# A change to a kernel

A Trainium2 kernel in raw Bass. Each change is traced through the code before it is run; then its result is given, and at the end why.

## The inputs

From the reference program:

~~~python
kernel_name = 'mk_adaln_attn_ffn_d1_seqx_r8_93ae92'
~~~

The reference program's inputs, by name, type and shape:

~~~text
x: float32 [128, 32, 128]
itok_B_0_2: int32 [128]
itok_B_0_63: int32 [128]
L0_cond_W1: float32 [128, 32]
L0_cond_b1: float32 [32]
L0_cond_v: float32 [32]
L0_attn_W_kv_down: float32 [128, 128]
L0_attn_W_k_up: float32 [128, 128]
L0_attn_W_v_up: float32 [128, 128]
L0_attn_W_q: float32 [128, 128]
L0_attn_W_q_rope: float32 [128, 32]
L0_attn_W_k_rope: float32 [128, 32]
L0_attn_W_o: float32 [128, 128]
L0_cond2_W: float32 [64, 128, 128]
L0_cond2_b: float32 [64, 128]
L0_ffn_gate_w: float32 [64, 128]
L0_ffn_gate_bias: float32 [64]
L0_ffn_We_gate: float32 [64, 128, 64]
L0_ffn_We_up: float32 [64, 128, 64]
L0_ffn_We_down: float32 [64, 64, 128]
L0_ffn_Ws_gate: float32 [128, 64]
L0_ffn_Ws_up: float32 [128, 64]
L0_ffn_Ws_down: float32 [64, 128]
~~~

## The kernel

This version passes the check below. Parts that the changes do not touch are left out, as marked.

~~~python
import numpy as np
import concourse.bass as bass
from concourse import mybir
from concourse.alu_op_type import AluOpType as ALU
from contextlib import ExitStack
F32 = mybir.dt.float32
F32R = mybir.dt.float32r
I32 = mybir.dt.int32
ACT = mybir.ActivationFunctionType
AX = mybir.AxisListType.X
P = 128
D = 128
SEQ = 32
NSEQ = 128
HEADS, HD = 16, 8
ROPE = 32
TOK = 512
NBLK = NSEQ * SEQ // TOK
TILES = TOK // P
SPT = P // SEQ
SPB = TOK // SEQ
CATS = 64
E, F = 64, 64
GROUPS, PER_GROUP, TOP_GROUPS, TOP_K = 8, 8, 4, 8
ROUTE_SCALE = 2.5
NPAIR = E // 2
UNITS = NPAIR + 1
# ... lines 28 to 41 left out
def shape_constants():
# ... lines 43 to 55 left out
    for i, n in enumerate((counts[0] - counts[2], counts[1] - counts[2], counts[2])):
# ... lines 57 to 66 left out
def adaln_attention_moe(nc, x_tok, x_feat, prompt, cats, cond_w, cond_b, weights, consts, gate_bias,
                        we_gate, we_up, we_down, ws_gu, ws_down, out):
    ctx = ExitStack()
    with ctx:
# ... lines 71 to 78 left out
        with ExitStack() as early:
            def sb_early(name, shape):
                return early.enter_context(nc.sbuf_tensor(name, shape, F32))
            wg_raw, wu_raw = sb_early("wg_raw", [P, UNITS, P]), sb_early("wu_raw", [P, NPAIR, P])
            wd_raw = sb_early("wd_raw", [P, UNITS, D])
            stats = sb_early("stats", [P, 8, NSEQ // SPT])
            pick = sb_early("pick", [P, 2, 2, P])
            x_early = sb_early("x_early", [P, 6, TOK])
        wg_lo, wu_lo = sb("wg_lo", [P, UNITS, P], F32R), sb("wu_lo", [P, NPAIR, P], F32R)
        wd_lo = sb("wd_lo", [P, UNITS, D], F32R)
        NH = 4
        c_hi1, c_lo1 = sb("c_hi1", [P, TOK], F32R), sb("c_lo1", [P, TOK], F32R)
        hid_hi, hid_lo = sb("hid_hi", [P, NH, TOK], F32R), sb("hid_lo", [P, NH, TOK], F32R)
        wg_hi, wu_hi = sb("wg_hi", [P, UNITS, P], F32R), sb("wu_hi", [P, NPAIR, P], F32R)
        wd_hi = sb("wd_hi", [P, UNITS, D], F32R)
        c_hi0, c_lo0 = sb("c_hi0", [P, TOK], F32R), sb("c_lo0", [P, TOK], F32R)
# ... lines 95 to 98 left out
        cat_row = sb("cat_row", [CATS, NSEQ], I32)
        cat_bias = sb("cat_bias", [P, NSEQ])
        xf = sb("xf", [P, TOK])
        s_t = sb("s_t", [P, NG, TILES * HG * SEQ])
        small = sb("small", [P, 16])
        h_feat = sb("h_feat", [P, TOK])
        q_sb = sb("q_sb", [P, TOK])
        k_blk = sb("k_blk", [P, HG, TOK])
# ... lines 107 to 110 left out
        rope_sum = sb("rope_sum", [2 * ROPE, TOK])
        k_rope = sb("k_rope", [ROPE, TOK])
# ... lines 113 to 117 left out
        x2_next = sb("x2_next", [P, TOK])
        c2_tok = att[:, :, :, :].rearrange("p t h d -> p (t h d)")
        c2 = sb("c2", [P, TOK])
# ... lines 121 to 125 left out
        cw_feat = sb("cw_feat", [2 * E, TOK // 2])
        c_hi, c_lo = [c_hi0, c_hi1], [c_lo0, c_lo1]
        NCW = 4
        cwb = sb("cwb", [P, NCW, TOK])
        hid = sb("hid", [P, NH, TOK])
        y = sb("y", [P, TOK])
        xf_in = [x_early[:, i, :] for i in range(4)] + [cwb[:, i, :] for i in range(4)]
        xt_in = [x_early[:, 4, :], x_early[:, 5, :]] + [xf[:, :]] * (NBLK - 2)
        q_first = x_early[:, 0:NG, :]
        wcat_first = wd_raw[:, NPAIR - SPB:NPAIR, :]
# ... lines 136 to 138 left out
        sel = hid[:, 0:2, :].rearrange(tiles32, l=SEQ)
        pool_act = [s_t[:, 0, :], s_t[:, 1, :], rt[:, :, :].rearrange("p a n -> p (a n)")]
        pt_i = best[:, :, :].rearrange("p a n -> p (a n)")[:, 0:NSEQ // SPT].bitcast(I32)
        cat_table = c2[0:CATS, 0:D]
        onehot = c2[0:CATS, D:D + NSEQ]
        cw_dram = nc.dram_tensor("cw_scratch", [E, NSEQ * SEQ], F32).ap()
        banks = ctx.enter_context(nc.psum_tensor("banks", [P, 8, 512], F32))
# ... lines 146 to 155 stand in the diff
                q_ps rope_ps k_ps k_again_ps q_ready rot_ready rope_summed k_ready v_ps v_ready rope_score_ps rope_mask_ready
                score_tile_ps score_read biased_tile sub_tile prob_tile probT_ps probT_ready av_ps att_ready attT_ps attT_ready
                wo_ps x2_ready c2tok_ps c2tok_ready c2_ps c2_ready gate_ps tanh_gate score_ready biased_ready cw_ready cwT_ps cwT_ready
                dve_chain c_hi_ready c_lo_ready x2_moved gate_done silu_done up_done weighted hid_ready hi_ready
                lo_ready down_done y_ready load_turn""".split():
            S[name] = sem(name)
        w_in = [sem(f"w_in{i}") for i in range(3 * (NPAIR // 8))]
# ... lines 163 to 170 left out
        def steps_in(p, b, last=False):
            if last or b is None:
                return [(p + AHEAD, b)] if b is not None and p + AHEAD < STEPS else []
            return [(p + AHEAD, b)] if p + AHEAD < STEPS else [(p + AHEAD - STEPS, b + 1)]
        def steps_behind(p, b, prev, moved, last=False):
# ... lines 176 to 183 stand in the diff
                for p in range(UNITS):
                    unit(b, p, b % 2, following, b == NBLK - 2, b > 0)
        def slot(b, p):
            return (b * UNITS + p) % NH
        def opening(blk):
            return isinstance(blk, int) and blk == 0
        def gate_bank(p):
            return A0 if p == LENT else U[0] if p == NPAIR else G[p % 2]
        def up_bank(p):
            return A2 if p == LENT else U[p % 2]
        def wait(eng, name, value):
            if not (isinstance(value, int) and value <= 0):
                eng.wait_ge(S[name], value)
# ... lines 197 to 203 stand in the diff
        ROUTE_FULL = {22: [0], 23: [2], 24: [4], 25: [6, 7], 26: [9], 27: [11], 28: [13], 29: [15]}
        ROUTE_HALF = {23: 1, 24: 3, 25: 5, 26: 8, 27: 10, 28: 12, 29: 14}
        WARM_BLANK = 8
        WARM = {12: 1, 13: 1, 14: 1, 15: 1}
        def half_tile(i):
            k, m = divmod(i, 3)
            part = slice(4 * k, 4 * k + 4)
            return tuple(a[:, part, :].rearrange("p a b -> p (a b)")
                         for a in ((wg_hi, wg_lo, wg_raw), (wu_hi, wu_lo, wu_raw), (wd_hi, wd_lo, wd_raw))[m])
        def weight_pair(k, m):
            raw = (wg_raw, wu_raw, wd_raw)[m][:, 8 * k:8 * k + 8, :].rearrange("p a b -> p (a b)")
            return raw, (we_gate, we_up, we_down)[m][:, bass.ts(k, 2 * TOK)]
        block = ctx.enter_context(nc.Block())
        @block.sync
        def _(sp):
            cond = W_COLS["kvT"][0]
            sp.dma_start(w[:, 0:cond], weights[:, 0:cond]).then_inc(S["cond_in"], 16)
            sp.dma_start(xf_in[0], x_feat[:, bass.ts(0, TOK)]).then_inc(S["x_in0"], 16)
# ... lines 222 to 230 stand in the diff
                sp.dma_start(*weight_pair(k, m)).then_inc(w_in[3 * k + m], 16)
            def token_load(i, name):
                sp.dma_start(xt_in[i].rearrange("p (t d) -> p t d", d=D), x_tok[:, bass.ts(i, TILES), :])\
                    .then_inc(S[name], 16)
            kinds = []
            def attention_loads(p, blk):
                if p == 0:
                    wait(sp, "x2_ready", blk)
                    if blk >= 2:
                        sp.wait_ge(S["pooled_ps"], blk + 1)
                    sp.sem_inc(S["load_turn"], 1)
                    sp.dma_start(xf[:, :], x_feat[:, bass.ds(blk * TOK, TOK)]).then_inc(S["res_in"], 16)
                elif p == 7 and blk >= 2:
                    sp.wait_ge(S["rope_summed"], blk + 1)
                    sp.dma_start(k_rope[:, :], rope_sum[ROPE:2 * ROPE, :]).then_inc(S["krope_in"], 16)
                elif p in range(9, 13):
                    if p == 9:
                        kinds.clear()
                    for s in range(4 * (p - 9), 4 * (p - 9) + 4):
                        kinds.append(sp.value_load(cat_row[0:1, bass.ds(blk * SPB + s, 1)], min_val=0, max_val=CATS - 1))
                elif p in range(13, 17):
                    if p == 13 and not opening(blk):
                        sp.wait_ge(S["score_tile_ps"], blk * TILES + TILES)
                    for s in range(4 * (p - 13), 4 * (p - 13) + 4):
                        sp.dma_start((wcat_first if opening(blk) else wcat)[:, s, :], cond_w[bass.ds(kinds[s] * D, D), :]).then_inc(S["wcat_in"], 16)
                elif p == 21 and 0 < blk < NBLK - 1:
                    sp.wait_ge(S["x2_ready"], blk + 1)
                    sp.sem_inc(S["load_turn"], 1)
                    token_load(blk + 1, "xt_in")
# ... lines 260 to 276 stand in the diff
            for p in range(AHEAD):
                attention_loads(p, 1)
            def unit_loads(b, p, par, following, last, prev):
                for step, blk in steps_in(p, following, last):
                    attention_loads(step, blk)
                if p < NPAIR and (prev or p >= 2):
                    if not prev and 2 + NCW <= p < 4 + NCW:
                        sp.wait_ge(S["hid_ready"], p - NCW + 1)
                    else:
                        sp.wait_ge(S["weighted"], b * NPAIR + (NPAIR + p - NCW + 1))
                    if p == (0 if prev else 2):
                        sp.sem_inc(S["load_turn"], 1)
                        sp.wait_ge(S["c2tok_ps"], b + 1)
                        sp.wait_ge(S["cw_stored"], (b + 1) * 32)
                    sp.sem_inc(S["load_turn"], 1)
                    src = cw_dram[2 * p:2 * p + 2, bass.ds(b * TOK, TOK)].unsqueeze(0).to_broadcast([F, 2, TOK])
                    sp.dma_start(cwb[:, p % NCW, :], src).then_inc(cwb_in[p % NCW], 16)
            pipeline(unit_loads)
            sp.wait_ge(S["y_free"], 16 * NBLK + 16)
        @block.scalar
        def _(act):
            def turned_probs(t, blk):
# ... lines 299 to 301 left out
                nc.scalar.copy(pt_sb[:, t % 2, :], ((U[0], A1)[t % 2] if opening(blk) else A1)[:, :]).then_inc(S["probT_ready"], 1)
            def key_masks(heads, blk):
                act.wait_ge(S["k_again_ps" if opening(blk) else "k_ps"], 1 if opening(blk) else blk + 1)
                wait(act, "score_tile_ps", blk * TILES)
                for h in heads:
                    nc.scalar.mul(k_blk[:, h, :], (G[1] if opening(blk) else A1)[:, :], C["head_of_group"][:, h:h + 1]).then_inc(S["k_ready"], 1)
            def pooled_out(i):
# ... lines 309 to 313 left out
                nc.scalar.copy(h_feat[:, :], (A0 if i == 0 else G[1] if i == 1 else A1)[:, :]).then_inc(S["pooled_ready"], 1)
            def attention_step(p, blk):
                if 1 <= p < 5:
                    if p == 1:
# ... lines 318 to 321 left out
                        else:
                            last = nc.scalar.copy(q_sb[:, :], A2[:, :])
# ... lines 324 to 326 left out
                elif 5 <= p < 9:
# ... lines 328 to 330 left out
                    for r in range(HG):
                        src = A0[32 * s:32 * s + 32, :].rearrange("p (t c r d) -> p t c r d", t=TILES, c=NG, r=HG)
                        dst = v_blk[32 * r:32 * r + 32, :, s, :, r * VC:r * VC + HD]
                        last = nc.scalar.copy(dst, src[:, :, :, r, :])
# ... lines 335 to 352 left out
                elif p == 17:
                    act.wait_ge(S["attT_ps"], blk + 1)
                    nc.scalar.copy((y if opening(blk) else att_feat)[:, :], A1[:, :]).then_inc(S["attT_ready"], 1)
                elif p == 19:
                    act.wait_ge(S["c2tok_ps"], blk + 1)
                    nc.scalar.copy(c2_tok, A1[:, :]).then_inc(S["c2tok_ready"], 1)
# ... lines 359 to 368 left out
                elif p == CWT:
                    act.wait_ge(S["cwT_ps"], blk + 1)
                    wait(act, "cw_stored", blk * 32)
                    nc.scalar.copy(cw_feat[:, :], (Y if opening(blk) else A0)[:, 0:TOK // 2]).then_inc(S["cwT_ready"], 1)
                elif p == CWT + 1:
                    dst = cw_dram[:, bass.ds(blk * TOK, TOK)].rearrange("e (u two n) -> e u two n", two=2, n=P)
# ... lines 375 to 378 left out
            def round_input(blk, par):
                if not opening(blk):
                    act.wait_ge(S["gate_done"], (blk - 1) * UNITS + 1)
                act.wait_ge(S["c2_ready"], blk + 1)
                nc.scalar.copy(c_hi[par][:, :], c2[:, :]).then_inc(S["c_hi_ready"], 1)
            def split(i):
                if i < NSPLIT:
                    act.wait_ge(w_in[3 * (i // 6) + i % 3], 16)
# ... lines 387 to 395 stand in the diff
            nc.scalar.activation(small[:, :], small[:, :], ACT.Tanh).then_inc(S["blank"], 1)
            def pool_hidden(g):
                act.wait_ge(S["hidden_ps"], g + 1)
                n = P * (POOLED[g][1] - POOLED[g][0])
                nc.scalar.activation(pool_act[g][:, 0:n], (A0, G[0], U[1])[g][:, 0:n], ACT.Tanh, bias=W["b1"])\
                    .then_inc(S["tanh_done"], 1)
            def pool_exp(g):
                act.wait_ge(S["pool_sub"], g + 1)
                part = pool_p[:, TILES * POOLED[g][0]:TILES * POOLED[g][1], :]
                nc.scalar.activation(part, part, ACT.Exp).then_inc(S["pool_exp"], 1)
# ... lines 406 to 410 left out
            pool_exp(0)
            act.wait_ge(S["proj_in"], 16)
            act.wait_ge(S["fold_ps"], 1)
            nc.scalar.copy(k_w[:, :], A2[:, 0:D])
            nc.scalar.copy(v_w[:, :], A2[:, D:2 * D])
            for i in range(2):
                nc.scalar.copy(rope_w[:, 2 * ROPE * i:2 * ROPE * i + ROPE], W["qr"][:, bass.ts(i, ROPE)])
                last = nc.scalar.copy(rope_w[:, 2 * ROPE * i + ROPE:2 * ROPE * (i + 1)],
                                      A2[:, 2 * D + ROPE * i:2 * D + ROPE * (i + 1)])
# ... lines 420 to 434 stand in the diff
                    act.wait_ge(S["cat_ps"], 1)
# ... lines 436 to 449 stand in the diff
                split(i)
            def silu(b, p):
                act.wait_ge(S["gate_done"], b * UNITS + p + 1)
                if p < NPAIR:
                    dst = hid[:, p, :] if b == 0 and p < 4 else gate_bank(p)[:, :]
                    nc.scalar.activation(dst, gate_bank(p)[:, :], ACT.Silu).then_inc(S["silu_done"], 1)
                else:
                    act.wait_ge(S["lo_ready"], b * UNITS + p - NH + 1)
                    nc.scalar.activation(hid[0:F, slot(b, p), :], gate_bank(p)[0:F, :], ACT.Silu)\
                        .then_inc(S["silu_done"], 1)
            def rounded(b, p):
                act.wait_ge(S["hid_ready"], b * UNITS + p + 1)
                n = P if p < NPAIR else F
                nc.scalar.copy(hid_hi[0:n, slot(b, p), :], hid[0:n, slot(b, p), :]).then_inc(S["hi_ready"], 1)
            def unit(b, p, par, following, last, prev):
# ... lines 465 to 469 left out
                if p == 1 and not prev:
                    silu(b, 2)
                    silu(b, 3)
                    attention_step(CWT, 0)
                    attention_step(CWT + 1, 0)
                if first and p == 3:
                    attention_step(p + AHEAD, 1)
                    steps = []
                if not lent:
                    if p > 0:
                        rounded(b, p - 1)
                    elif prev:
                        rounded(b - 1, UNITS - 1)
                for step, blk in steps:
                    attention_step(step, blk)
# ... lines 485 to 488 left out
                if p == Y_STORED and prev:
                    act.wait_ge(S["y_ready"], b + 1)
                    act.dma_start(out[:, bass.ds(b * TOK - TOK, TOK)], y[:, :]).then_inc(S["y_free"], 16)
                if not prev and p in SPLITS:
                    split(SPLITS[p])
                if p == X2_MOVED:
                    act.wait_ge(S["y_free"], b * 16 + 16)
                    nc.scalar.copy(y[:, :], x2_next[:, :]).then_inc(S["x2_moved"], 1)
            pipeline(unit)
            rounded(NBLK - 1, UNITS - 1)
            act.wait_ge(S["y_ready"], NBLK + 1)
            act.dma_start(out[:, bass.ts(NBLK - 1, TOK)], y[:, :]).then_inc(S["y_free"], 16)
        @block.gpsimd
        def _(pool):
# ... lines 503 to 505 left out
            def attention_step(p, blk):
                if 6 <= p < 10:
                    t = p - 6
                    pool.wait_ge(S["biased_tile"], blk * TILES + t + 1)
                    s = s_t[:, t, :].rearrange("p (h k) -> p h k", k=SEQ)
                    nc.gpsimd.tensor_sub(s, s, head_max[:, t, :].unsqueeze(2).to_broadcast([P, TILES * HG, SEQ]))\
                        .then_inc(S["sub_tile"], 1)
                elif p == 20:
                    pool.wait_ge(S["score_ready"], blk + 1)
                    nc.gpsimd.tensor_add(biased[:, :, :], score[:, :, :],
                                         gbias[:, :].unsqueeze(1).to_broadcast([P, TILES, E])).then_inc(S["biased_ready"], 1)
            def split(i):
                pool.wait_ge(S["split_hi"], i + 1)
                if i < NSPLIT:
                    hi, lo, raw = half_tile(i)
                    nc.gpsimd.tensor_sub(lo, raw, hi.bitcast(F32)).then_inc(S["split_lo"], 1)
                else:
                    nc.gpsimd.tensor_sub(wg_lo[:, NPAIR, :], wg_raw[:, NPAIR, :], wg_hi[:, NPAIR, :].bitcast(F32))
                    nc.gpsimd.tensor_sub(wd_lo[0:F, NPAIR, :], wd_raw[0:F, NPAIR, :],
                                         wd_hi[0:F, NPAIR, :].bitcast(F32)).then_inc(S["split_lo"], 1)
# ... lines 526 to 534 left out
            for u in range(2):
                for i in range(2):
                    pair = C["ident"][:, E * i + 2 * u:E * i + 2 * u + 2].unsqueeze(1).to_broadcast([P, F, 2])
                    last = nc.gpsimd.tensor_copy(pick[:, u, i, :].rearrange("p (f two) -> p f two", two=2), pair)
            last.then_inc(S["pick_ready"], 1)
            rope_add(0)
# ... lines 541 to 547 stand in the diff
            pool.wait_ge(S["cw_ready"], 1)
            for i in range(7, BEFORE_UNITS):
                split(i)
# ... lines 551 to 557 stand in the diff
                for step, blk in steps_behind(p, following, prev, TWO_TILES, last):
                    if step == 1:
                        rope_add(blk)
                    attention_step(step, blk)
            pipeline(unit)
        @block.vector
        def _(dve):
# ... lines 565 to 569 left out
            def rotate(blk):
                ps = G[0] if blk == 1 else A0
                dve.wait_ge(S["rope_ps"], blk + 1)
                for i in range(2):
                    rows = slice(2 * ROPE * i, 2 * ROPE * (i + 1))
                    last = nc.vector.tensor_mul(
                        rot[:, i, :].rearrange("p (s t) -> p s t", t=SEQ),
                        ps[rows, :].rearrange("p (s t) -> p s t", t=SEQ),
                        C["rotary"][rows].unsqueeze(1).to_broadcast([2 * ROPE, SPB, SEQ]))
# ... lines 579 to 584 left out
            def attention_step(p, blk):
                if p == 0:
                    steps[0] = 0
                elif 1 <= p < 5:
# ... lines 589 to 593 left out
                    if h < 2 or blk >= 2:
                        nc.vector.tensor_scalar(k_blk[:, h, :], A1[:, :], C["head_of_group"][:, h:h + 1], None, ALU.mult)\
                            .then_inc(S["k_ready"], 1)
                elif p == 5:
                    dve.wait_ge(S["rope_score_ps"], blk + 1)
                    nc.vector.tensor_add(rope_mask[:, :, :], A2[:, 0:TILES * SEQ].rearrange("p (t k) -> p t k", k=SEQ),
                                         C["causal"].unsqueeze(1).to_broadcast([P, TILES, SEQ]))\
                        .then_inc(S["rope_mask_ready"], 1)
                elif 6 <= p < 10:
# ... lines 603 to 605 left out
                    dve.wait_ge(S["score_tile_ps"], blk * TILES + t + 1)
                    if opening(blk):
                        s = s_t[:, t, :].rearrange("p (h k) -> p h k", k=SEQ)
                        ps = first_scores[t].rearrange("p (h k) -> p h k", k=SEQ)
                        bias = rope_mask[:, t, :].unsqueeze(1).to_broadcast([P, HEADS, SEQ])
                    else:
                        s = s_t[:, t, :].rearrange("p (t h k) -> p t h k", h=HG, k=SEQ)
                        ps = (A2, A1)[t % 2][:, :].rearrange("p (t h k) -> p t h k", h=HG, k=SEQ)
                        bias = rope_mask[:, :, :].unsqueeze(2).to_broadcast([P, TILES, HG, SEQ])
                    nc.vector.tensor_add(s, ps, bias).then_inc(S["score_read"], 1)
# ... lines 616 to 618 left out
                elif 13 <= p < 17:
# ... lines 620 to 625 left out
                    nc.vector.tensor_mul(att[:, t, :, :], ps[:, :, 0:HD],
                                         rden[:, t, :].unsqueeze(2).to_broadcast([P, HEADS, HD]))\
                        .then_inc(S["att_ready"], 1)
                elif p == 18:
                    wait(dve, "x2_moved", blk)
                    dve.wait_ge(S["res_in"], 16 * blk + 16)
                    dve.wait_ge(S["wo_ps"], blk + 1)
                    nc.vector.tensor_add(x2_next[:, :], A0[:, :], xf[:, :]).then_inc(S["x2_ready"], 1)
                elif p == 20:
                    dve.wait_ge(S["c2_ps"], blk + 1)
                    nc.vector.tensor_add(c2[:, :].rearrange("p (s t) -> p s t", t=SEQ),
                                         A0[:, :].rearrange("p (s t) -> p s t", t=SEQ),
                                         cat_bias[:, bass.ds(blk * SPB, SPB)].unsqueeze(2).to_broadcast([P, SPB, SEQ]))\
# ... lines 639 to 647 left out
            rest = rt[:, 0, :].rearrange("p (t e) -> p t e", e=E)
# ... lines 649 to 661 left out
            def routing(step, blk):
# ... lines 663 to 688 left out
                elif step == 10:
                    last = nc.vector.tensor_add(flat, flat, group_left.unsqueeze(2).to_broadcast([P, TG, PER_GROUP]))
# ... lines 691 to 693 left out
                elif step == 12:
                    for t in range(TILES):
                        last = nc.vector.match_replace(rest[:, t, :], best[:, t, :], biased[:, t, :], TAKEN)
# ... lines 697 to 700 left out
                elif step == 14:
                    last = nc.vector.tensor_reduce(small[:, 0:TILES], rest, AX, ALU.add)
                elif step == 15:
# ... lines 704 to 706 left out
                    nc.vector.tensor_mul(cw[:, :, :], rest, small[:, 4:4 + TILES].unsqueeze(2)
                                         .to_broadcast([P, TILES, E])).then_inc(S["cw_ready"], 1)
# ... lines 709 to 715 left out
            def setup(ins):
                pool_steps[0] += 1
                ins.then_inc(S["pool_chain"], 1)
                dve.wait_ge(S["pool_chain"], pool_steps[0])
# ... lines 720 to 724 left out
            def over_row(a, g):
                return tiles_of(a, g).unsqueeze(2).to_broadcast([P, TILES * (POOLED[g][1] - POOLED[g][0]), SEQ])
            def select(first, last):
                n = TILES * (last - first)
                return nc.vector.tensor_tensor(
                    sel[:, TILES * first:TILES * last, :], C["side"].unsqueeze(1).to_broadcast([P, n, SEQ]),
                    target[:, TILES * first:TILES * last].unsqueeze(2).to_broadcast([P, n, SEQ]), ALU.is_equal)
            def pool_scores(g):
# ... lines 733 to 735 left out
                setup(nc.vector.scalar_tensor_tensor(
                    part, tiles_of(sel, g), MASKED, (A1, U[0], U[0])[g][:, 0:n].rearrange("p (n l) -> p n l", l=SEQ),
# ... lines 738 to 740 left out
            def pool_weights(g):
                part = tiles_of(pool_p, g)
                dve.wait_ge(S["pool_exp"], g + 1)
# ... lines 744 to 748 left out
            def spread_part(i, s):
# ... lines 750 to 752 left out
                nc.vector.transpose(pool_pt[rows, :, s, :], pool_p[rows, bass.ts(i, TILES), :]).then_inc(S["pool_spread"], 1)
# ... lines 754 to 757 left out
            dve.sem_inc(S["weighted"], NPAIR)
            setup(nc.vector.memset(vrep[:, :, :], 0.0))
            dve.wait_ge(S["cond_in"], 16)
            for t in range(TILES):
                rows = slice(SEQ * t, SEQ * t + SEQ)
                last = nc.vector.tensor_copy(vrep[rows, t, :], W["vcol"][rows].to_broadcast([SEQ, SEQ]))
            last.then_inc(S["vrep_ready"], 1)
# ... lines 765 to 770 left out
            setup(select(0, 1))
            pool_scores(0)
            setup(nc.vector.tensor_scalar(count[0], is_kind[0], C["count"][:, 0:1], C["count"][:, 2:3], ALU.mult, ALU.add))
            setup(nc.vector.scalar_tensor_tensor(count[1], is_kind[1], C["count"][:, 1:2], count[0], ALU.mult, ALU.add))
# ... lines 775 to 781 stand in the diff
            def rest_of_input(blk, par):
                dve.wait_ge(S["c_hi_ready"], blk + 1)
                nc.vector.tensor_sub(c_lo[par][:, :], c2[:, :], c_hi[par][:, :].bitcast(F32)).then_inc(S["c_lo_ready"], 1)
            rotate(0)
            for p in range(UNITS):
                attention_half_step(p, 0)
# ... lines 788 to 798 stand in the diff
                    rest_of_input(0, 0)
                    dve.wait_ge(S["rot_ready"], 2)
                    dve.wait_ge(S["rope_score_ps"], 1)
                    nc.vector.tensor_add(rope_sum[:, :], rot[:, 0, :], rot[:, 1, :]).then_inc(S["rope_summed"], 1)
                    keys_moved(1)
            attention_step(0, 1)
            attention_step(5, 1)
            def total(blk):
                dve.wait_ge(S["down_done"], blk * UNITS + UNITS)
                dve.wait_ge(S["x2_moved"], blk + 1)
                nc.vector.tensor_add(y[:, :], Y[:, :], y[:, :]).then_inc(S["y_ready"], 1)
            def gate_up(p):
                dve.wait_ge(S["silu_done"], p + 1)
                dve.wait_ge(S["up_done"], p + 1)
                nc.vector.tensor_mul(hid[:, p, :], hid[:, p, :], U[p % 2]).then_inc(S["weighted"], 1)
            def unit(b, p, par, following, last, prev):
                now = steps_behind(p, following, prev, TWO_TILES, last)
# ... lines 816 to 818 left out
                dve.wait_ge(S["silu_done"], b * UNITS + p + 1)
                if p < NPAIR and not first:
                    loaded = b * NPAIR // NCW + p // NCW + 1 - (1 if p % NCW < 2 else 0)
                    dve.wait_ge(cwb_in[p % NCW], 16 * loaded)
                    if b * UNITS + p >= NH:
                        dve.wait_ge(S["lo_ready"], b * UNITS + p - NH + 1)
                    nc.vector.tensor_mul(hid[:, slot(b, p), :], gate_bank(p)[:, :], cwb[:, p % NCW, :])\
# ... lines 826 to 828 left out
                if p < NPAIR:
                    dve.wait_ge(S["up_done"], b * NPAIR + p + 1)
                    dve.wait_ge(S["weighted"], (b + 1) * NPAIR + p + 1)
                else:
                    dve.wait_ge(S["down_done"], b * UNITS + p - NH + 1)
                n, up = (P, up_bank(p)[:, :]) if p < NPAIR else (F, gate_bank(p)[F:2 * F, :])
                if first and p < 2:
                    dve.wait_ge(S["cwb_ps"], p + 1)
                    up = first_bank[p]
# ... lines 838 to 840 left out
                nc.vector.tensor_mul(hid[0:n, slot(b, p), :], hid[0:n, slot(b, p), :], up).then_inc(S["hid_ready"], 1)
# ... lines 842 to 846 left out
                for step, blk in now:
                    if step == 0:
                        rotate(blk)
                    attention_step(step, blk)
                    if step == LOW:
# ... lines 852 to 857 stand in the diff
        def _(pe):
            def mm(dst, lhsT, rhs, **k):
                k.setdefault("start", True)
                k.setdefault("stop", True)
                return nc.tensor.matmul(dst, lhsT, rhs, **k)
            def first_products(blk):
# ... lines 864 to 868 left out
                mm(A0[:, :], rope_w[:, :], h_feat[:, :]).then_inc(S["rope_ps"], 1)
                mm(A2[:, :], W["q"], h_feat[:, :]).then_inc(S["q_ps"], 1)
                mm(A1[:, :], k_w[:, :], h_feat[:, :]).then_inc(S["k_ps"], 1)
                if opening(blk):
                    mm(G[1][:, :], k_w[:, :], h_feat[:, :]).then_inc(S["k_again_ps"], 1)
            def value_products(blk):
                pe.wait_ge(S["rot_ready"], blk + 1)
                for t in range(TILES):
                    last = mm(A0[:, bass.ts(t, P)], h_feat[:, bass.ts(t, P)], v_w[:, :])
                last.then_inc(S["v_ps"], 1)
            def attention_step(p, blk):
# ... lines 880 to 884 left out
                elif p == 5:
# ... lines 886 to 892 left out
                    for s in range(SPB):
                        t, r = divmod(s, SPT)
                        last = mm(A2[32 * r:32 * r + 32, bass.ts(t, SEQ)], rope_sum[0:ROPE, bass.ts(s, SEQ)],
                                  k_rope[:, bass.ts(s, SEQ)])
                    last.then_inc(S["rope_score_ps"], 1)
                elif p == 6 and opening(blk):
# ... lines 899 to 901 left out
                    for t in range(TILES):
                        for g in range(NG):
                            for r in range(SPT):
                                tok = bass.ts(t * SPT + r, SEQ)
                                last = mm(first_scores[t][32 * r:32 * r + 32, bass.ts(g, P)], q_first[:, g, tok], k_blk[:, :, tok])
                        last.then_inc(S["score_tile_ps"], 1)
                elif p in (6, 8) and not opening(blk):
                    pair = (p - 6, p - 5)
# ... lines 910 to 917 stand in the diff
                        t, r = divmod(s, SPT)
                        for g in pair:
                            rows = slice(32 * g, 32 * g + 32)
                            last = mm((A2, A1)[g % 2][32 * r:32 * r + 32, bass.ts(t, P)], q_sb[rows, bass.ts(s, SEQ)],
                                      k_blk[rows, :, bass.ts(s, SEQ)], tile_position=(32 * g, 32 * r))
                    last.then_inc(S["score_tile_ps"], 2)
                if 12 <= p < 16:
# ... lines 925 to 934 left out
                    for g in range(NG):
                        probs = s_t[:, t, bass.ts(g, P)] if opening(blk) else s_t[:, g, bass.ts(t, P)]
                        last = nc.tensor.transpose(((U[0], A1)[t % 2] if opening(blk) else A1)[:, bass.ts(g, P)], probs, C["ident"])
                    last.then_inc(S["probT_ps"], 1)
                if 13 <= p < 17:
                    t = p - 13
                    pe.wait_ge(S["probT_ready"], blk * TILES + t + 1)
                    if t == 0:
                        if opening(blk):
                            pe.wait_ge(S["v_ready"], TILES)
                        else:
                            pe.wait_ge(S["weighted"], blk * NPAIR + LENT + 1)
                    elif t == 1 and opening(blk):
                        pe.wait_ge(S["biased_tile"], 1)
                    elif t == 1:
                        pe.wait_ge(S["hid_ready"], (blk - 1) * UNITS + LENT + 1)
                    elif t >= 2:
                        pe.wait_ge(S["att_ready"], blk * TILES + t - 1)
                    for g in range(NG):
                        for r in range(SPT):
                            last = mm((A0, A2)[t % 2][32 * r:32 * r + 32, bass.ts(g, HG * VC)],
                                      pt_sb[:, t % 2, g * P + 32 * r:g * P + 32 * r + 32], v_blk[:, t, r, g, :])
                    last.then_inc(S["av_ps"], 1)
                elif p == 17:
                    pe.wait_ge(S["att_ready"], blk * TILES + TILES)
                    for t in range(TILES):
                        last = nc.tensor.transpose(A1[:, bass.ts(t, P)], att[:, t, :, :].rearrange("p h d -> p (h d)"),
                                                   C["ident"])
                    last.then_inc(S["attT_ps"], 1)
                elif p == 18:
                    pe.wait_ge(S["attT_ready"], blk + 1)
                    mm(A0[:, :], W["o"], (y if opening(blk) else att_feat)[:, :]).then_inc(S["wo_ps"], 1)
                elif p == 19:
                    pe.wait_ge(S["x2_ready"], blk + 1)
                    pe.wait_ge(S["wcat_in"], blk * (16 * SPB) + 16 * SPB)
                    for s in range(SPB):
                        t, r = divmod(s, SPT)
                        last = mm(A1[32 * r:32 * r + 32, bass.ts(t, D)], x2_next[:, bass.ts(s, SEQ)],
# ... lines 973 to 979 left out
                elif p == 21:
                    pe.wait_ge(S["c2_ready"], blk + 1)
                    for t in range(TILES):
                        last = mm(A2[:, bass.ts(t, E)], c2[:, bass.ts(t, P)], W["gate"])
# ... lines 984 to 986 left out
                elif p == CWT:
                    pe.wait_ge(S["cw_ready"], blk + 1)
                    for t in range(0, TILES, 2):
                        last = nc.tensor.transpose((Y if opening(blk) else A0)[:, bass.ts(t // 2, P)], cw[:, t:t + 2, :].rearrange("p t e -> p (t e)"),
# ... lines 991 to 993 left out
            for _ in range(WARM_BLANK):
                mm(U[1][:, 0:P], pool_pt[:, 0, :, :].rearrange("p s j -> p (s j)"), pool_pt[:, 0, :, :].rearrange("p s j -> p (s j)"))
            def warm(n, dst=U[1]):
                for _ in range(n):
                    mm(dst[:, 0:P], C["ident"], C["ident"])
            def pool_hidden(g):
                first, last = POOLED[g]
                pe.wait_ge(S[f"x_in{g}"], 16 * (last - first))
                for i in range(first, last):
                    for t in range(TILES):
                        ins = mm((A0, G[0], U[1])[g][32 * t:32 * t + 32, bass.ts(i - first, P)], W["w1"],
                                 xf_in[i][:, bass.ts(t, P)])
                ins.then_inc(S["hidden_ps"], 1)
            def pool_scores(g):
                n = POOLED[g][1] - POOLED[g][0]
                pe.wait_ge(S["tanh_done"], g + 1)
                dst = (A1, U[0], U[0])[g][:, 0:P * n].rearrange("p (i t l) -> p i t l", t=TILES, l=SEQ)
                hidden = pool_act[g][:, 0:P * n].rearrange("p (i n) -> p i n", n=P)
                for t in range(TILES):
                    for s in range(SPT):
                        last = mm(dst[32 * s:32 * s + 32, :, t, :], vrep[:, t, :], hidden[:, :, bass.ts(s, SEQ)])
                last.then_inc(S["score_ps"], 1)
            def pool_out(i):
                pe.wait_ge(S["pool_spread"], SPT * (i + 1))
# ... lines 1018 to 1025 left out
                dst = A0 if i == 0 else G[1] if i == 1 else A1
                for t in range(TILES):
                    last = mm(dst[:, bass.ts(t, P)], xt_in[i][:, bass.ts(t, D)], pool_pt[:, t, :, :].rearrange("p s j -> p (s j)"))
# ... lines 1029 to 1032 left out
            warm(2)
            pe.wait_ge(S["vrep_ready"], 1)
# ... lines 1035 to 1037 left out
            mm(A2[:, 0:width], W["kvT"], w[:, first:first + width]).then_inc(S["fold_ps"], 1)
            warm(5)
            pool_hidden(1)
            warm(2)
# ... lines 1042 to 1044 left out
            for p in range(CWT):
                if p == 1:
                    pool_scores(1)
                attention_step(p, 0)
                if p == 6:
                    pool_hidden(2)
                elif p == 16:
# ... lines 1052 to 1061 stand in the diff
                    mm(A1[:, :], k_w[:, :], h_feat[:, :]).then_inc(S["k_ps"], 1)
                    pe.wait_ge(S["tanh_gate"], 1)
                    mm(A2[:, :], W["q"], h_feat[:, :]).then_inc(S["q_ps"], 1)
                if p >= 9:
# ... lines 1066 to 1077 stand in the diff
                    last.then_inc(S["cwb_ps"], 1)
            def three(dst, w_hi, w_lo, m_hi, m_lo, first, final):
                mm(dst, w_hi, m_hi, start=first, stop=False)
# ... lines 1081 to 1087 stand in the diff
                if p == 0:
# ... lines 1089 to 1096 stand in the diff
                if p == LENT:
                    if following is not None:
# ... lines 1099 to 1106 stand in the diff
                    .then_inc(S["gate_done"], 1)
            def up(b, p, par, following, prev):
                if p == LENT:
                    if following is not None:
                        pe.wait_ge(S["score_read"], following * TILES + TILES - 1)
                elif b == 0 and p in (2, 3, 4, 5):
                    pe.wait_ge(S["weighted"], NPAIR + p - 1)
                elif p >= 2:
                    pe.wait_ge(S["hid_ready"], b * UNITS + (p - 3 if p == LENT + 2 else p - 1))
                elif p == 0 and prev:
                    pe.wait_ge(S["hid_ready"], b * UNITS)
                three(up_bank(p)[:, :], wu_hi[:, p, :], wu_lo[:, p, :], c_hi[par][:, :], c_lo[par][:, :], True, True)\
                    .then_inc(S["up_done"], 1)
            def unit(b, p, par, following, last, prev):
# ... lines 1121 to 1130 left out
                elif prev:
                    down(b - 1, UNITS + p - NH)
                if p < NPAIR and not ahead:
                    up(b, p, par, following, prev)
                steps = steps_behind(p, following, prev, SECOND_ROUND, last)
# ... lines 1136 to 1138 left out
                elif not prev and p == 1:
                    attention_step(5, 1)
# ... lines 1141 to 1145 left out
                for step, blk in steps:
                    attention_step(step, blk)
            pe.sem_inc(S["y_ready"], 1)
            pipeline(unit)
            for p in range(UNITS - NH, UNITS):
                down(NBLK - 1, p)
def kernel(x, itok_B_0_2, itok_B_0_63, L0_cond_W1, L0_cond_b1, L0_cond_v, L0_attn_W_kv_down, L0_attn_W_k_up,
# ... lines 1153 to 1160 left out
    def experts_in(a):
        a = np.asarray(a).reshape(NPAIR, 2, D, F)
        return np.ascontiguousarray(np.transpose(a, (2, 0, 3, 1)).reshape(D, E * F))
    def experts_out(a):
        a = np.asarray(a).reshape(NPAIR, 2, F, D)
        return np.ascontiguousarray(np.transpose(a, (2, 1, 0, 3)).reshape(2 * F, NPAIR * D))
    tokens = np.asarray(x).reshape(NSEQ * SEQ, D)
    arrays = {
        "x_tok": tokens.reshape(NBLK * TILES, P, D).transpose(1, 0, 2),
        "x_feat": tokens.T,
        "prompt": np.repeat(np.asarray(itok_B_0_2).reshape(NSEQ // SPT, SPT).T, SEQ, axis=0),
        "cats": np.asarray(itok_B_0_63).reshape(1, NSEQ),
        "cond_w": np.asarray(L0_cond2_W).reshape(CATS * D, D),
# ... lines 1174 to 1184 left out
        "ws_down": np.asarray(L0_ffn_Ws_down),
# ... lines 1186 to 1192 left out
    result = nc.dram_tensor("out_feat", (D, NSEQ * SEQ), F32, kind="ExternalOutput").ap()
    adaln_attention_moe(nc, *args, result)
    got = run_bass_kernel_spmd(nc, [feeds], core_ids=[0]).results[0]["out_feat"]
    return np.ascontiguousarray(got.T.reshape(NSEQ, SEQ, D))
~~~

## The check

Each version is built for the chip and then run in the instruction-level simulator with its race detector on. The run must end, and the outputs must be finite and agree with the reference within bounds. A version can fail by a data race, a semaphore race, a deadlock, NaN or inf, wrong values, a read of memory that it has not written, or a refusal by the build. The simulator fills memory that was never written with NaN and refuses most reads of bytes that still belong to an earlier tile.

## Change 1, to the kernel above

~~~diff
--- before.py
+++ after.py
@@ -146,10 +146,10 @@
         A0, A1, A2, G0, G1, U0, U1, Y = [banks[:, i, :] for i in range(8)]
         G, U = [G0, G1], [U0, U1]
         first_scores = [A2, A1, G0, G1]
-        first_bank = [Y, A1]
+        first_bank = [Y, G1]
         S = {}
         for name in """cond_in consts_in proj_in prompt_in cats_in x_in0 x_in1 x_in2 xt_in0 xt_in1 xt_in blank pt_blank
-                vrep_ready onehot_ready pool_chain pool_spread
+                vrep_ready row_in onehot_ready pool_chain pool_spread
                 ws_in split_hi split_lo setup fold_ps folded cat_ps cat_read hidden_ps tanh_done score_ps pool_sub pool_exp
                 pool_prob pooled_ps pooled_ready
                 cwb_ps pick_ready res_in krope_in krope_ready wcat_in cw_stored y_free cwb_in0 cwb_in1 cwb_in2 cwb_in3
@@ -176,8 +176,8 @@
             if not prev and p in moved:
                 return [(step, 1) for step in moved[p]]
             return steps_in(p, b, last)
-        TWO_TILES = {0: [], 1: [6, 7], 2: [], 3: [8, 9], 4: []}
-        SECOND_ROUND = {3: [], 4: [8]}
+        TWO_TILES = {0: [], 1: [7], 2: [], 3: [8, 9], 4: []}
+        SECOND_ROUND = {2: [], 3: [], 4: [8]}
         def pipeline(unit):
             for b in range(NBLK):
                 following = b + 1 if b + 1 < NBLK else None
@@ -197,7 +197,7 @@
         POOLED = [(0, 1), (1, 4), (4, 8)]
         NSPLIT = 24
         BEFORE_UNITS = 8
-        SPLITS = {**{p: p + 2 for p in range(6, 18)}, 24: 20, 25: 21, 26: 22, 27: 23, 28: 24}
+        SPLITS = {p: i for i, p in enumerate((6, 7, 8, 10, 11, 12, 14, 15, 16, 18, 19, 20, 22, 23, 24, 26, 27), BEFORE_UNITS)}
         CHAIN = 21
         CWT = 31
         ROUND, LOW = 22, 30
@@ -222,9 +222,9 @@
             sp.dma_start(pt_i, prompt).then_inc(S["prompt_in"], 16)
             sp.dma_start(w[:, cond:], weights[:, cond:]).then_inc(S["proj_in"], 16)
             sp.dma_start(xt_in[0].rearrange("p (t d) -> p t d", d=D), x_tok[:, 0:TILES, :]).then_inc(S["xt_in0"], 16)
+            sp.dma_start(cat_row[:, :], cats.to_broadcast([CATS, NSEQ])).then_inc(S["row_in"], 16)
             for i in range(1, 4):
                 sp.dma_start(xf_in[i], x_feat[:, bass.ts(i, TOK)]).then_inc(S["x_in1"], 16)
-            sp.dma_start(cat_row[:, :], cats.to_broadcast([CATS, NSEQ])).then_inc(S["cats_in"], 16)
             sp.dma_start(cat_table, cond_b).then_inc(S["cats_in"], 16)
             sp.dma_start(gbias[:, :], gate_bias.to_broadcast([P, E])).then_inc(S["cats_in"], 16)
             def weight_load(k, m):
@@ -260,17 +260,17 @@
             for i in range(4, NBLK):
                 sp.dma_start(xf_in[i], x_feat[:, bass.ts(i, TOK)]).then_inc(S["x_in2"], 16)
             token_load(1, "xt_in1")
-            sp.wait_ge(S["cats_in"], 48)
+            sp.wait_ge(S["row_in"], 16)
             for p in range(9, 17):
                 attention_loads(p, 0)
-            attention_loads(0, 0)
             for m in range(3):
                 weight_load(1, m)
             for k in (2, 3):
                 for m in range(2):
                     weight_load(k, m)
             sp.dma_start(wg_raw[:, NPAIR, :], ws_gu).then_inc(S["ws_in"], 16)
-            sp.dma_start(wd_raw[0:F, NPAIR, :], ws_down).then_inc(S["ws_in"], 16)
+            for i in range(2):
+                sp.dma_start(wd_raw[F * i:F * i + F, NPAIR, :], ws_down).then_inc(S["ws_in"], 16)
             sp.wait_ge(S["c2tok_ps"], 1)
             for k in (2, 3):
                 weight_load(k, 2)
@@ -387,9 +387,9 @@
                     hi, lo, raw = half_tile(i)
                     nc.scalar.copy(hi, raw).then_inc(S["split_hi"], 1)
                 else:
-                    act.wait_ge(S["ws_in"], 32)
+                    act.wait_ge(S["ws_in"], 48)
                     nc.scalar.copy(wg_hi[:, NPAIR, :], wg_raw[:, NPAIR, :])
-                    nc.scalar.copy(wd_hi[0:F, NPAIR, :], wd_raw[0:F, NPAIR, :]).then_inc(S["split_hi"], 1)
+                    nc.scalar.copy(wd_hi[:, NPAIR, :], wd_raw[:, NPAIR, :]).then_inc(S["split_hi"], 1)
             act.dma_start(c[:, :], consts).then_inc(S["consts_in"], 16)
             act.sem_inc(S["y_free"], 16)
             act.wait_ge(S["blank"], 1)
@@ -420,15 +420,15 @@
             last.then_inc(S["folded"], 1)
             pool_hidden(1)
             pooled_out(0)
+            act.dma_start(xf[:, :], x_feat[:, 0:TOK]).then_inc(S["res_in"], 16)
             for p in range(CWT):
                 attention_step(p, 0)
-                if p == 4:
-                    split(0)
-                    split(1)
-                elif p == 8:
+                if p == 8:
                     pool_exp(1)
                 elif p == EXPS:
                     pool_hidden(2)
+                    split(0)
+                    split(1)
                     split(2)
                     split(3)
                 elif p == 17:
@@ -436,14 +436,13 @@
                     nc.scalar.copy(cat_bias[:, :], Y[:, P:2 * P]).then_inc(S["cat_read"], 1)
                     split(4)
                     split(5)
-                elif p == 18:
+                elif p == 19:
                     pooled_out(1)
-                elif p == 19:
                     split(6)
-                    pool_exp(2)
                 elif p == 20:
                     round_input(0, 0)
                 elif p == 21:
+                    pool_exp(2)
                     split(7)
             attention_step(1, 1)
             for i in range(8, BEFORE_UNITS):
@@ -541,7 +540,7 @@
             pool.wait_ge(S["krope_ready"], 1)
             for p in range(UNITS):
                 if p == 20:
-                    pool.wait_ge(S["cats_in"], 48)
+                    pool.wait_ge(S["cats_in"], 32)
                 attention_step(p, 0)
                 if 10 <= p < 17:
                     split(p - 10)
@@ -551,7 +550,10 @@
             def unit(b, p, par, following, last, prev):
                 pool.wait_ge(S["hi_ready"], b * UNITS + p + 1)
                 n = P if p < NPAIR else F
-                nc.gpsimd.tensor_sub(hid_lo[0:n, slot(b, p), :], hid[0:n, slot(b, p), :],
+                if p == NPAIR or (p == 0 and b):
+                    pool.wait_ge(S["lo_ready"], b * UNITS + p)
+                rest = hid_lo[:, slot(b, p), :] if p < NPAIR else hid_hi[F:2 * F, slot(b, p), :]
+                nc.gpsimd.tensor_sub(rest, hid[0:n, slot(b, p), :],
                                      hid_hi[0:n, slot(b, p), :].bitcast(F32)).then_inc(S["lo_ready"], 1)
                 if not prev and p in SPLITS:
                     split(SPLITS[p])
@@ -775,7 +777,7 @@
             pool_weights(0)
             dve.wait_ge(S["pt_blank"], 1)
             spread(0)
-            dve.wait_ge(S["cats_in"], 48)
+            dve.wait_ge(S["row_in"], 16)
             setup(nc.vector.tensor_copy(onehot, cat_row[:, :]))
             nc.vector.tensor_scalar(onehot, onehot, C["index"][0:CATS], None, ALU.is_equal).then_inc(S["onehot_ready"], 1)
             setup(select(1, NBLK))
@@ -788,11 +790,10 @@
                 attention_step(p, 0)
                 if p == 5:
                     pool_scores(1)
-                elif p == 9:
+                elif p == 16:
                     pool_weights(1)
-                elif p == 16:
+                elif p == 18:
                     spread(1)
-                elif p == 18:
                     pool_scores(2)
                 elif p == 20:
                     rotate(1)
@@ -852,6 +853,7 @@
                         rest_of_input(blk, 1 - par)
             gate_up(0)
             gate_up(1)
+            attention_step(6, 1)
             pipeline(unit)
             total(NBLK - 1)
         @block.tensor
@@ -910,8 +912,6 @@
                     if p == 6:
                         pe.wait_ge(S["rope_mask_ready"], blk + 1)
                         pe.wait_ge(S["k_ready"], blk * HG + HG)
-                        if blk == 1:
-                            pe.wait_ge(S["hid_ready"], 2)
                     else:
                         pe.wait_ge(S["score_read"], blk * NG + 2)
                     for s in range(SPB):
@@ -1052,10 +1052,11 @@
                     pool_scores(2)
                 elif p == 9:
                     pe.wait_ge(S["onehot_ready"], 1)
+                    pe.wait_ge(S["cats_in"], 32)
                     mm(Y[:, P:2 * P], cat_table, onehot).then_inc(S["cat_ps"], 1)
-                elif p == 18:
+                elif p == 19:
                     pool_out(1)
-                elif p == 19:
+                elif p == 20:
                     pe.wait_ge(S["pooled_ready"], 2)
                     mm(G[0][:, :], rope_w[:, :], h_feat[:, :]).then_inc(S["rope_ps"], 1)
                 elif p == 21:
@@ -1066,12 +1067,15 @@
                     warm(WARM.get(p, 0), Y)
             def first_weights():
                 pe.wait_ge(S["cat_read"], 1)
-                warm(7, Y)
+                warm(1, Y)
                 attention_step(CWT, 0)
+                attention_step(6, 1)
                 pe.wait_ge(S["cwT_ready"], 1)
                 pe.wait_ge(S["k_ready"], 2 * HG)
                 pe.wait_ge(S["pick_ready"], 1)
                 for u in range(2):
+                    if u == 1:
+                        pe.wait_ge(S["silu_done"], 4)
                     dst = first_bank[u].rearrange("p (u two n) -> p two u n", two=2, n=P)
                     for i in range(2):
                         last = mm(dst[:, i], pick[:, u, i, :], cw_feat[:, :])
@@ -1081,7 +1085,6 @@
                 mm(dst, w_lo, m_hi, start=False, stop=False)
                 return mm(dst, w_hi, m_lo, start=False, stop=final)
             def down(b, p):
-                n = P if p < NPAIR else F
                 pe.wait_ge(S["lo_ready"], b * UNITS + p + 1)
                 if b == 0 and p % 4 == 0:
                     pe.wait_ge(S["split_lo"], 3 * (p // 4) + 3 if p < NPAIR else NSPLIT + 1)
@@ -1089,8 +1092,13 @@
                     if b == 0:
                         pe.wait_ge(S["weighted"], NPAIR + 1)
                     pe.wait_ge(S["y_ready"], b + 1)
-                three(Y[:, :], wd_hi[0:n, p, :], wd_lo[0:n, p, :], hid_hi[0:n, slot(b, p), :], hid_lo[0:n, slot(b, p), :],
-                      p == 0, p == UNITS - 1).then_inc(S["down_done"], 1)
+                if p == NPAIR:
+                    mm(Y[:, :], wd_hi[:, p, :], hid_hi[:, slot(b, p), :], start=False, stop=False)
+                    last = mm(Y[:, :], wd_lo[0:F, p, :], hid_hi[0:F, slot(b, p), :], start=False, stop=True)
+                else:
+                    last = three(Y[:, :], wd_hi[:, p, :], wd_lo[:, p, :], hid_hi[:, slot(b, p), :], hid_lo[:, slot(b, p), :],
+                                 p == 0, False)
+                last.then_inc(S["down_done"], 1)
             def gate(b, p, par, following):
                 if b == 0 and p % 4 == 0:
                     pe.wait_ge(S["split_lo"], 3 * (p // 4) + 2 if p < NPAIR else NSPLIT + 1)
@@ -1099,8 +1107,10 @@
                         pe.wait_ge(S["v_ready"], following * TILES + TILES)
                 elif p == NPAIR:
                     pe.wait_ge(S["hid_ready"], b * UNITS + (p - 1))
-                elif b == 0 and p in (2, 3, 4, 5):
+                elif b == 0 and p in (2, 3, 4):
                     pe.wait_ge(S["silu_done"], p - 1)
+                elif b == 0 and p == 5:
+                    pe.wait_ge(S["hid_ready"], 2)
                 else:
                     pe.wait_ge(S["weighted"], (b + 1) * NPAIR + (p - 3 if p == LENT + 2 else p - 1))
                 three(gate_bank(p)[:, :], wg_hi[:, p, :], wg_lo[:, p, :], c_hi[par][:, :], c_lo[par][:, :], True, True)\
~~~

### Trace

1. The hunks in order.
- `first_bank[1]` goes from A1 to G1, and a semaphore `row_in` is added.
- `TWO_TILES[1]` goes from `[6, 7]` to `[7]`, and `SECOND_ROUND` gains `2: []`.
- `SPLITS` gets new positions.
- On SP: `cat_row` moves to `row_in`, `attention_loads(0, 0)` goes, and `ws_down` is loaded twice.
- On ACT: `ws_in` is awaited at 48, `wd_hi` is copied over 128 partitions, the block-0 `xf` load is issued here, and several splits, `pool_exp(2)` and `pooled_out(1)` move.
- On Pool: `cats_in` 32, and the shared unit's remainder goes to `hid_hi[F:2 * F]`, with `lo_ready` waits.
- On DVE: `row_in`, the pooling steps move, and `attention_step(6, 1)` is added before the pipeline.
- On PE: the `hid_ready` 2 wait in step 6 goes, `cats_in` is awaited at p 9, `pool_out(1)` and rope move one step, `first_weights` gains `attention_step(6, 1)` and a `silu_done` 4 wait, `down(NPAIR)` takes two matmuls, and `gate(5)` waits for `hid_ready` 2.

2. `row_in`/`cats_in`. One DMA feeds `row_in`, awaited at 16 by SP before `value_load` and by DVE before `tensor_copy(onehot, cat_row)`. Two DMAs feed `cats_in`, awaited at 32 by PE before it reads `cat_table` and by Pool before it reads `gbias`. Both waits are for the full sum, so no partial count can satisfy them.

3. `xf` for block 0. Does the ACT DMA race with the SP load of block 1? `attention_loads(0, 1)` waits for `x2_ready` 1, and DVE raises that after `res_in` 16 and its read of `xf`. The early inputs `xf_in` and `xt_in[0:2]` lie in `x_early` and `cwb`, not in `xf`. That load is ordered. The removed call also incremented `load_turn`, for which no waiter is printed.

4. Shared expert. `ws_gu` and two `ws_down` halves make 48. The second half fills `wd_raw[64:128, 32]`, outside `wcat_first`, which is units 16..31. `wd_hi[:, 32]` therefore holds the high weights twice, and `hid_hi` holds the high part on 0..63 and the remainder on 64..127. The first matmul gives hi·hi + hi·lo and the second adds lo·hi on 64 rows, so the sum equals the old three. Slot reuse: DVE at p == NPAIR waits for `down_done` at p - NH + 1, so the old reader of the slot is done before `hid_ready`, then `hi_ready`, then the Pool write. The added `lo_ready` values (b*33+32, or b*33 at p 0) equal the increments already issued. Pool writing at start partition 64 from inputs at 0 is something the Trainium skill does not settle either way.

5. `SPLITS`: 17 positions map to splits 8..24. `gate(12)` needs 11, whose last is split 10 at unit 8. `gate(20)` needs 17, with split 16 at unit 16. `gate(28)` needs 23, with split 22 at unit 24. `gate(32)` needs 25, with split 24 at unit 27. Each comes at least four units early.

6. Setup moves. DVE `spread(1)` at 18 follows `wo_ps` from PE 18, and PE `pool_out(1)` at 19 waits for eight spreads. ACT `pooled_out(1)` at 19 then frees PE at 20, and DVE `rotate(1)` at 20 needs that rope product. `pool_exp(2)` at ACT 21 needs `pool_scores(2)` from DVE 18. No cycle appears in these.

7. G1 as a bank. u == 1 waits for `silu_done` 4, so silu 3 has read G1. ACT issues `silu(b, 2)` and `silu(b, 3)` ahead of `attention_step(CWT, 0)`, whose `cwT_ready` PE already awaits, so this wait adds no cycle. `gate(5)`, the next user of G1, waits for `hid_ready` 2, after DVE has read `first_bank[1]`. The call site of `first_weights` is left out. The dropped `hid_ready` 2 wait protected A1, which no longer holds the weights.

8. Step 6 of block 1, engine by engine. `steps_behind` returns `[(step, 1) for step in moved[p]]` for p in `moved` while `prev` is false. PE's list lost its default step at p 2, and `first_weights` now calls `attention_step(6, 1)`: `score_tile_ps` goes from 4 to 6. DVE's list lost step 6, and the new call before `pipeline(unit)` supplies it: it waits for 5 and raises `score_read`.

9. Who else uses `TWO_TILES`? Pool does: `for step, blk in steps_behind(p, following, prev, TWO_TILES, last):`. Before, p 1 gave it steps 6 and 7. Now the lists for p 0..4 of block 0 are [], [7], [], [8, 9], []. Is a replacement call added on Pool? Its hunks change only the `cats_in` value and the `unit` remainder. Between `split(i)` and `def unit` no `attention_step(6, 1)` stands, and `pipeline(unit)` follows directly. Left-out lines 526-534 are unchanged and precede Pool's block-0 loop, so they cannot supply it.

10. The consequence. Pool's step 6 subtracts `head_max[:, 0]` from `s_t[:, 0]` and raises `sub_tile`. Block 0 raises `sub_tile` to 4. Block 1 now raises it for tiles 1, 2 and 3 only, to 7 instead of 8. ACT's exponentials, the consumer, are in left-out lines. By the per-tile numbering of its companions (`biased_tile` at blk*TILES+t+1), tile 0 would pass at 5 on tile 1's increment, and tile 3 would need 8.

11. Can the eighth increment come from block 2? Pool's block-2 step 6 waits for `biased_tile` 9, which needs DVE's tile of block 2 and so `score_tile_ps` 9 from PE. PE reaches that only after block 1's probability transposes and `probT_ready`, which hang on ACT's exponentials of block 1. The ring closes: ACT, Pool, DVE, PE, ACT.

12. Weighing. The other places close on printed lines, apart from the unseen call site and Pool's partition offset. The missing Pool step is certain from printed lines. Its visible effect rests on the unseen ACT wait, but a per-tile or per-block count both fall one short in block 1. Were ACT not counting it, tile 0 would only lack its maximum subtraction. The forecast is that the run stops with ACT waiting for `sub_tile`.

Verdict before the run: it deadlocks (chance of passing: 5 in 100).

### Result

The version failed with a data race.

~~~text
PsumBankConflict: PSUM bank conflict (core 0): PE WRITE(banks) and the earlier DVE READ(banks) both use PSUM bank 2, partitions 0-31, and nothing orders them: the earlier instruction is DVE instruction #109 and engine PE is only synchronized with DVE instructions through #108.
Prior Instruction I-5530 : DVE TensorTensor wait:S[score_tile_ps]>=5 out=[dt.float32@s_t_set:[[2048, 128], [1, 512]]] in=[dt.float32@banks_set+1024:[[4096, 128], [1, 512]], dt.float32@rope_mask_set:[[128, 128], [32, 4], [0, 4], [1, 32]]] op=AluOpType.add  update:S[score_read]++1
Current Instruction I-8597 :  PE Matmult wait:S[k_ready]>=8 out=[dt.float32@banks_set+1024:[[4096, 32], [1, 128]]] in=[dt.float32@k_blk_set:[[2048, 32], [512, 4], [1, 32]], dt.float32@q_sb_set:[[512, 32], [1, 32]]] start_tensor_calc=True stop_tensor_calc=True tile_size=(32, 32) tile_position=(0, 0) 
~~~

## Trying a fix

The DVE read is `attention_step(6, 1)` on tile 0: it waits for `score_tile_ps` 5 (1*4+0+1) and reads A2, bank 2. The PE write has `k_ready` 8, the first rows of `q_sb` and `tile_position=(0, 0)`: the opening matmul of PE step 6 for block 1. Block 0 leaves `score_tile_ps` at 4, so one step 6 had already run; this is a second. The added call in `first_weights` is one; the other is likely the default at unit 1, since `TWO_TILES` fits an unprinted `AHEAD` of 5. The added `2: []` then drops only step 7. The repair must empty unit 1, keeping the early call. The converse slip is on Pool: `TWO_TILES[1]` lost step 6 and nothing replaces it (trace steps 9 and 10), so Pool needs its own call.

~~~diff
--- before.py
+++ after.py
@@ -178,5 +178,5 @@
             return steps_in(p, b, last)
         TWO_TILES = {0: [], 1: [7], 2: [], 3: [8, 9], 4: []}
-        SECOND_ROUND = {2: [], 3: [], 4: [8]}
+        SECOND_ROUND = {1: [], 2: [], 3: [], 4: [8]}
         def pipeline(unit):
             for b in range(NBLK):
@@ -562,4 +562,5 @@
                         rope_add(blk)
                     attention_step(step, blk)
+            attention_step(6, 1)
             pipeline(unit)
         @block.vector
~~~

PE, DVE and Pool should each run step 6 of block 1 once: `score_tile_ps` stops at 6 before step 8, and `sub_tile` reaches 8. Pool now waits for `biased_tile` 5 before unit 0; DVE works on that tile before its own unit 0, so no ring is visible. The risk is the unprinted value of `AHEAD`, the left-out lines around `first_weights`, and a later race on G1 or the shared expert that the first fault hid. The printed counts favour a pass. Chance of passing: 82 in 100.

The patched version passed the check.

The pass bears out that unit 1 held the duplicate, so an `AHEAD` of 5, which the try inferred for a left-out line, fits. The patch cures the fault and keeps the early step 6. The Pool call was not tested alone, so the run does not prove that it was needed; it makes Pool wait for that tile before unit 0. The `2: []` entry is likely idle. The patched version was not run on a chip.

## Why change 1 failed

Two engines on one PSUM bank and quadrant need an order between them, as the message and the Trainium skill's PSUM page both state. Before the change PE issued block 1's step 6 once, and DVE's read itself waited for that issue. The repeated copy's own waits, `rope_mask_ready` and `k_ready`, were already met and follow nothing in that read. A chip would likely be harmed too: that page has a matmul racing a read raise a collision error and corrupt reads.

The trace in hindsight. Step 8 went wrong: "PE's list lost its default step at p 2, and `first_weights` now calls `attention_step(6, 1)`". It took the step blanked at unit 2 to be step 6 without evaluating `p + AHEAD`. `AHEAD` is not printed, but the printed lists point to 5: the old `TWO_TILES` holds steps 6 to 9 over units 0 to 4, and `SECOND_ROUND` moved step 8 from unit 3 to unit 4. Unit 2 is therefore step 7, and unit 1, absent from the new list, is step 6. Its count "from 4 to 6" misses the second `then_inc(..., 2)`, which takes it to 8.

Steps 9 and 10 were right that Pool lost step 6, which the printed lines show. The hang forecast from it in steps 11 and 12 was not seen; the bank conflict came first. Step 11's "PE reaches that only after block 1's probability transposes" rests on the same miscount: with the duplicate, block 1's step 8 would already take `score_tile_ps` to 10, past the 9 it names. Step 12's "The other places close on printed lines" was false as well, since step 6 on PE did not close.

To carry over. When a scheduled step is hoisted to an explicit call, work out for every engine which loop index produced it by default, and check that the step is issued exactly once on each engine that has work in it.
